# A change to a kernel

A Trainium2 kernel in Tile for eight cores. Each change is traced through the code before it is run; then its result is given, and at the end why.

## The inputs

The reference program's inputs, by name, type and shape, before any split over the cores:

~~~text
x: bfloat16 [2708, 512]
adj: bfloat16 [2708, 2708]
L0_gnn_W: bfloat16 [512, 512]
L0_gnn_b: bfloat16 [512]
L2_gnn_W_sa: bfloat16 [512, 512]
L2_gnn_a_sa: bfloat16 [1, 1024]
L2_gnn_W_gcnb: bfloat16 [512, 512]
L2_gnn_b_gcnb: bfloat16 [512]
L2_gnn_Wa: bfloat16 [1, 1024]
L2_gnn_ba: bfloat16 [1]
L2_gnn_Wb: bfloat16 [1, 1024]
L2_gnn_bb: bfloat16 [1]
L3_gnn_weight: bfloat16 [512, 512]
~~~

## The kernel

This version passes the check below.

~~~python
import math
from concourse import bass, mybir
from concourse.kernels.custom_comms.operand import DstId, remote_transfer
from concourse.libnrt import PhysicalAddress, get_dma_mask_from_physical, logical_to_physical_core_id
BF = mybir.dt.bfloat16
F16 = mybir.dt.float16
F32 = mybir.dt.float32
A = mybir.AluOpType
AF = mybir.ActivationFunctionType
N = 2708
D = 512
NT = 22
OWN = 339
ROWS = [(0, 128), (128, 128), (256, 83)]
PIECES = [(0, 8), (8, 16), (16, 22)]
E_SHIFT = 64.0
def kt(t):
    return 128 if t < 16 else 112 if t < NT - 1 else 100
def k0(t):
    return 128 * t if t < 16 else 2048 + 112 * (t - 16)
def input_shard_spec():
    return {}
def kernel(tc, ins, outs):
    nc = tc.nc
    x, adj, out = ins["x"], ins["adj"], outs[0]
    groups = [list(range(8))]
    from contextlib import ExitStack
    with ExitStack() as es:
        cpool = es.enter_context(tc.sbuf_pool(name="const", bufs=1))
        wk = es.enter_context(tc.sbuf_pool(name="work", bufs=2))
        pp = es.enter_context(tc.psum_pool(name="ps", bufs=8))
        def const(shape, dt, name):
            return cpool.tile(shape, dt, name=name)
        def bank(dt=F32):
            return pp.tile([128, 512 if dt == F32 else 1024], dt, name="bank", tag="bank")
        yg = cpool.tile([128, NT, D], F16, name="yg", tag="yg")
        x1g = cpool.tile([128, NT, D], F16, name="x1g", tag="x1g")
        x2g = const([128, NT, D], F16, "x2g")
        bag = const([128, NT, D], BF, "bag")
        srg = const([128, NT], F32, "srg")
        ces = ExitStack()
        cc = ces.enter_context(
            tc.collective(
                replica_groups=groups,
                shared_outs=[yg[:], x1g[:], x2g[:], bag[:], srg[:]],
                sems=15,
            )
        )
        sem_i = [0]
        E = mybir.EngineType
        es.enter_context(tc.manual_schedule(engines={E.PE, E.DVE, E.Activation, E.Pool, E.SP}))
        def gather(dst, src, p, width):
            nonlocal cc
            sem = cc.sems[sem_i[0]]
            sem_i[0] += 1
            t0, t1 = PIECES[p]
            q, m = (16, 128) if p < 2 else (14, 84)
            d = dst[: 8 * q, t0:t1, :] if width > 1 else dst[: 8 * q, t0:t1]
            pat = "R (c q) f -> S (q R) c f" if width > 1 else "R (c q) f -> S (q R) (c f)"
            inc = cc.remote_dma_broadcast_einops(d, src[:m], remote_sem=sem, repeat=pat, sizes={"q": q})
            cc.wait_inc(sem, inc, acquire=[d])
        warm = const([128, 1], F32, "warm")
        w0n = cpool.tile([128, 4, D], BF, name="w0n", tag="wn")
        nc.scalar.dma_start(out=w0n[:], in_=ins["L0_gnn_W"][:].rearrange("(t p) f -> p t f", p=128))
        pid = nc.sync.partition_id()
        pid = nc.s_assert_within(nc.sync.snap(pid), 0, 7)
        lrow = nc.s_assert_within(nc.sync.snap(pid - (pid // 4) * 4 + 2704), 2704, 2707)
        av = adj[0:2704, :].rearrange("(m r) f -> r m f", r=8)
        xv = x[0:2704, :].rearrange("(m r) f -> r m f", r=8)
        natall = cpool.tile([128, 3, N], BF, name="natall", tag="nat")
        nat = [natall[:, i, :] for i in range(3)]
        xo = [cpool.tile([128, D], BF, name=f"xo{i}", tag=f"xo{i}") for i in range(3)]
        for i, (o, n) in enumerate(ROWS):
            m = min(n, 338 - o)
            if i < 2:
                nc.sync.dma_start(out=xo[i][:m], in_=xv[bass.ds(pid, 1), o : o + m, :])
            if i == 1:
                nc.sync.dma_start(out=xo[2][:82], in_=xv[bass.ds(pid, 1), 256:338, :])
                nc.sync.dma_start(out=xo[2][82:83], in_=x[bass.ds(lrow, 1), :])
            nc.sync.dma_start(out=nat[i][:m], in_=av[bass.ds(pid, 1), o : o + m, :])
            if m < n:
                nc.sync.dma_start(out=nat[i][m:n], in_=adj[bass.ds(lrow, 1), :])
        nc.vector.memset(warm[:], 0.0)
        nc.scalar.activation(warm[:], warm[:], AF.Sqrt)
        identb = const([128, 128], BF, "identb")
        nc.gpsimd.memset(identb[:], 0.0)
        nc.gpsimd.affine_select(
            out=identb[:], in_=identb[:], pattern=[[-1, 128]], compare_op=A.not_equal, fill=1.0, base=0,
            channel_multiplier=1,
        )
        identh = const([128, 128], F16, "identh")
        nc.gpsimd.tensor_copy(identh[:], identb[:])
        onesh = const([128, 128], F16, "onesh")
        nc.vector.memset(onesh[:], 1.0)
        ones16 = const([128, 1], F16, "ones16")
        nc.vector.memset(ones16[:], 16.0)
        eps = const([128, 1], F32, "eps")
        nc.vector.memset(eps[:], 1e-5)
        nhalf = const([128, 1], F32, "nhalf")
        nc.gpsimd.memset(nhalf[:], -0.5)
        nc.vector.memset(srg[:], 0.0)
        adjT = const([128, NT, OWN], BF, "adjT")
        nc.gpsimd.memset(adjT[96:128, 16:22, :], 0.0)
        def last_rows(w, rhs, between):
            o, n = ROWS[2]
            sT = wk.tile([128, 4, 83], F16, name="sT", tag="sT", bufs=1)
            def turn(f):
                nc.tensor.transpose(tr[:n, f * 128 : f * 128 + 128], sT[:, f, :], identh[:])
            for f in range(4):
                av = bank()
                for t in range(NT):
                    k = kt(t)
                    nc.tensor.matmul(
                        av[:, :n], rhs[:k, t, f * 128 : f * 128 + 128], w[:k, t, o : o + n],
                        start=t == 0, stop=t == NT - 1,
                    )
                nc.scalar.copy(sT[:, f, :], av[:, :n])
            between()
            tr = bank(F16)
            for f in range(4):
                turn(f)
            return tr
        def zt():
            return wk.tile([128, D], F32, name="z", tag="z", bufs=4)
        def small(name, w=1):
            return wk.tile([128, w], F32, name=name, tag=name, bufs=4)
        def rpow(dst, src):
            nc.gpsimd.tensor_tensor(dst, src, nhalf[: src.shape[0]], A.pow)
        def w3_half(h):
            pb = bank(BF)
            for k in range(2):
                f = 2 * h + k
                for o in range(4):
                    c = k * 512 + o * 128
                    nc.tensor.transpose(pb[:, c : c + 128], w3n[:, o, f * 128 : f * 128 + 128], identb[:])
            return pb
        pbw = bank()
        for _ in range(7):
            nc.tensor.matmul(
                pbw[:], onesh[:], onesh[:].unsqueeze(1).broadcast_to([128, 4, 128]), start=True, stop=True
            )
        w0t = cpool.tile([128, 4, D], BF, name="w0t", tag="wt")
        incT = const([128, NT, OWN], F16, "incT")
        scr = incT[:, 0:8, :].rearrange("p a b -> p (a b)")[:, 0:N]
        rs3 = const([128, 3], F32, "rs3")
        d3 = const([128, 3], F32, "d3")
        c3 = const([128, 3], F32, "c3")
        nc.vector.memset(c3[:], 1.0)
        nc.vector.memset(rs3[:], 1.0)
        dd = [d3[:, i : i + 1] for i in range(3)]
        ys = [cpool.tile([128, D], F16, name=f"ys{i}", tag=f"ys{i}") for i in range(3)]
        nc.gpsimd.memset(ys[2][64:96], 0.0)
        xT = cpool.tile([128, 4, OWN], BF, name="xT", tag="xT")
        act_copy, dve_copy = nc.scalar.copy, nc.vector.tensor_copy
        def nat_transposes(i, a, b, eng):
            o, n = ROWS[i]
            pb = bank(BF)
            for t in range(a, b):
                k = kt(t)
                c = (t - a) * 128
                nc.tensor.transpose(pb[:k, c : c + n], nat[i][:n, k0(t) : k0(t) + k], identb[:n, :n])
            pv = pb[:].rearrange("p (a b) -> p a b", a=8)
            if b < NT:
                eng(adjT[:, a:b, o : o + n], pv[:, : b - a, :n])
            else:
                eng(adjT[:112, a : b - 1, o : o + n], pv[:112, : b - 1 - a, :n])
                eng(adjT[:100, b - 1, o : o + n], pv[:100, b - 1 - a, :n])
        def count(i):
            n = ROWS[i][1]
            nc.vector.tensor_scalar(scr[:n], nat[i][:n], 0.0, 0.0, A.is_gt, A.add, accum_out=c3[:n, i : i + 1])
        rsa = const([128, 1], F32, "rsa")
        def row_sum(i):
            n = ROWS[i][1]
            h = 1120 if i == 0 else 0
            if h:
                nc.scalar.activation(scr[:n, :h], nat[i][:n, :h], AF.Copy, accum_out=rsa[:n])
            nc.vector.tensor_scalar(
                scr[:n, h:], nat[i][:n, h:], 1.0, 1.0, A.mult, A.add, accum_out=rs3[:n, i : i + 1]
            )
            if h:
                nc.vector.tensor_tensor(rs3[:n, i : i + 1], rs3[:n, i : i + 1], rsa[:n], A.add)
            rpow(dd[i][:n], rs3[:n, i : i + 1])
        def x_transposes(i, eng):
            o, n = ROWS[i]
            pb = bank(BF)
            for f in range(4):
                nc.tensor.transpose(pb[:, f * 128 : f * 128 + n], xo[i][:n, f * 128 : f * 128 + 128], identb[:n, :n])
            eng(xT[:, :, o : o + n], pb[:, 0:512].rearrange("p (a b) -> p a b", a=4)[:, :, 0:n])
        yacc = [None] * 3
        def y_matmul(i):
            o, n = ROWS[i]
            yacc[i] = bank()
            for f in range(4):
                nc.tensor.matmul(yacc[i][:n], xT[:, f, o : o + n], w0t[:, f, :], start=f == 0, stop=f == 3)
        def y_out(i):
            n = ROWS[i][1]
            nc.scalar.activation(ys[i][:n], yacc[i][:n], AF.Identity, scale=dd[i][:n])
            gather(yg, ys[i], i, D)
        for h, eng in ((0, dve_copy), (1, dve_copy)):
            pb = bank(BF)
            for k in range(2):
                f = 2 * h + k
                for o in range(4):
                    c = k * 512 + o * 128
                    nc.tensor.transpose(pb[:, c : c + 128], w0n[:, o, f * 128 : f * 128 + 128], identb[:])
            eng(w0t[:, 2 * h : 2 * h + 2, :], pb[:].rearrange("p (a b) -> p a b", a=2))
        x_transposes(0, act_copy)
        y_matmul(0)
        row_sum(0)
        x_transposes(1, dve_copy)
        x_transposes(2, dve_copy)
        y_out(0)
        b0b = const([128, D], BF, "b0b")
        junk = const([1, 16], F16, "junk")
        nc.sync.dma_start(out=junk[:, 0:8], in_=ys[0][0:1, 0:8])
        nc.sync.dma_start(out=b0b[:], in_=ins["L0_gnn_b"][:].unsqueeze(0).broadcast_to([128, D]))
        nat_transposes(0, 0, 8, act_copy)
        row_sum(1)
        nat_transposes(0, 8, 16, dve_copy)
        y_matmul(1)
        nat_transposes(0, 16, 22, act_copy)
        y_out(1)
        nat_transposes(1, 0, 8, dve_copy)
        y_matmul(2)
        row_sum(2)
        nat_transposes(1, 8, 16, act_copy)
        nat_transposes(1, 16, 22, dve_copy)
        y_out(2)
        acc0 = [bank() for _ in range(2)] + [None]
        def rows_t(acc, w, rhs, i, ts):
            o, n = ROWS[i]
            for t in ts:
                k = kt(t)
                nc.tensor.matmul(acc[:n], w[:k, t, o : o + n], rhs[:k, t, :], start=t == 0, stop=t == NT - 1)
        def part_rows(acc, w, rhs, i, p):
            rows_t(acc, w, rhs, i, range(*PIECES[p]))
        part_rows(acc0[0], adjT, yg, 0, 0)
        nat_transposes(2, 0, 8, act_copy)
        count(0)
        count(1)
        nat_transposes(2, 8, 16, dve_copy)
        nat_transposes(2, 16, 22, act_copy)
        part_rows(acc0[1], adjT, yg, 1, 0)
        nc.sync.dma_start(out=junk[:, 8:16], in_=ys[2][0:1, 0:8])
        alb = const([128, 2, D], BF, "alb")
        nc.sync.dma_start(
            out=alb[:],
            in_=ins["L2_gnn_a_sa"][:].rearrange("a (k f) -> a k f", k=2).broadcast_to([128, 2, D]),
        )
        wsa = const([128, 4, D], BF, "wsa")
        nc.sync.dma_start(out=wsa[:], in_=ins["L2_gnn_W_sa"][:].rearrange("(t p) f -> p t f", p=128))
        wg = const([128, 4, D], BF, "wg")
        nc.sync.dma_start(out=wg[:], in_=ins["L2_gnn_W_gcnb"][:].rearrange("(t p) f -> p t f", p=128))
        w3n = cpool.tile([128, 4, D], BF, name="w3n", tag="wn")
        nc.sync.dma_start(out=w3n[:], in_=ins["L3_gnn_weight"][:].rearrange("(t p) f -> p t f", p=128))
        wab1 = const([128, 4, 2], BF, "wab1")
        wab2 = const([128, 2, D], BF, "wab2")
        bab = const([128, 2], BF, "bab")
        bgb = const([128, D], BF, "bgb")
        nc.sync.dma_start(out=bgb[:], in_=ins["L2_gnn_b_gcnb"][:].unsqueeze(0).broadcast_to([128, D]))
        for k, (w, b) in enumerate([("L2_gnn_Wa", "L2_gnn_ba"), ("L2_gnn_Wb", "L2_gnn_bb")]):
            with nc.allow_non_contiguous_dma(reason="small weight column"):
                nc.sync.dma_start(
                    out=wab1[:, :, k], in_=ins[w][0, 0:D].rearrange("(t p) -> p t", p=128)
                )
            nc.sync.dma_start(out=wab2[:, k, :], in_=ins[w][:, D : 2 * D].broadcast_to([128, D]))
            nc.sync.dma_start(out=bab[:, k : k + 1], in_=ins[b][:].unsqueeze(0).broadcast_to([128, 1]))
        def stats(z, n):
            st = small("st", 6)
            mv = small("mv", 2)
            nc.vector.bn_stats(st[:n], z[:n])
            nc.vector.bn_aggr(mv[:n], st[:n])
            return mv
        def std_of(mv, n):
            sd = small("sd")
            nc.scalar.activation(sd[:n], mv[:n, 1:2], AF.Sqrt, bias=eps[:n])
            return sd
        def rstd_of(mv, n):
            ve = small("ve")
            rs = small("rs")
            nc.vector.tensor_scalar(ve[:n], mv[:n, 1:2], 1e-5, None, A.add)
            rpow(rs[:n], ve[:n])
            return rs
        part_rows(acc0[0], adjT, yg, 0, 1)
        rows_t(acc0[0], adjT, yg, 0, range(16, 19))
        h3 = const([128, 3], F32, "h3")
        id3 = const([128, 3], F32, "id3")
        ideg = [id3[:, i : i + 1] for i in range(3)]
        hb = const([128, OWN], F16, "hb")
        pre = [cpool.tile([128, D], F32, name=f"pre{i}", tag=f"pre{i}") for i in range(3)]
        def pre_row(i):
            n = ROWS[i][1]
            nc.gpsimd.tensor_tensor(pre[i][:n], xo[i][:n], b0b[:n], A.add)
        def pre_row2(i):
            n = ROWS[i][1]
            dy = zt()
            nc.scalar.activation(dy[:n], ys[i][:n], AF.Identity, scale=dd[i][:n])
            nc.gpsimd.tensor_tensor(pre[i][:n], pre[i][:n], dy[:n], A.add)
        def inc_mask(a, b):
            s = (slice(None), slice(a, b), slice(None))
            nc.vector.tensor_scalar(incT[s], adjT[s], 0.0, None, A.is_gt)
        def inc_mul(a, b):
            s = (slice(None), slice(a, b), slice(None))
            nc.vector.tensor_tensor(
                incT[s], incT[s], hb[:].unsqueeze(1).broadcast_to([128, b - a, OWN]), A.mult
            )
        def inc_add(a, b, eng=nc.vector):
            s = (slice(None), slice(a, b), slice(None))
            eng.tensor_tensor(incT[s], incT[s], adjT[s], A.add)
        count(2)
        for i in range(3):
            pre_row(i)
        pre_row2(0)
        cm = const([128, 3], F32, "cm")
        nc.vector.tensor_scalar(cm[:], c3[:], 1e-24, None, A.max)
        nc.gpsimd.tensor_tensor(h3[:], cm[:], nhalf[:].broadcast_to([128, 3]), A.pow)
        pre_row2(1)
        pre_row2(2)
        inc_mask(0, 8)
        hc = const([128, 3], F32, "hc")
        nc.vector.tensor_scalar(hc[:], h3[:], 60000.0, None, A.min)
        pbh = bank()
        for i, (o, n) in enumerate(ROWS):
            dg = wk.tile([128, 128], F16, name="dgh", tag="dgh", bufs=8)
            nc.vector.tensor_scalar(dg[:n, :n], identb[:n, :n], hc[:n, i : i + 1], None, A.mult)
            nc.tensor.matmul(pbh[:, o : o + n], onesh[:n, :], dg[:n, :n], start=True, stop=True)
        rows_t(acc0[0], adjT, yg, 0, range(19, 22))
        nc.scalar.copy(hb[:], pbh[:, :OWN])
        inc_mask(8, 22)
        x1 = [cpool.tile([128, D], F16, name=f"x1_{i}", tag=f"x1_{i}") for i in range(3)]
        nc.gpsimd.memset(x1[2][64:96], 0.0)
        vcol = const([128, 4, 2], F32, "vcol")
        vb = const([128, 2, D], F16, "vb")
        def v_product(j):
            k, f = 1 - j // 4, j % 4
            pr = wk.tile([128, D], F32, name="vprod", tag="vprod", bufs=2)
            nc.gpsimd.tensor_tensor(pr[:], wsa[:, f, :], alb[:, k, :], A.mult)
            nc.scalar.activation(pr[:], pr[:], AF.Copy, accum_out=vcol[:, f, k : k + 1])
        def l0_end(i, fill, vs=()):
            n = ROWS[i][1]
            z = zt()
            nc.vector.scalar_tensor_tensor(z[:n], acc0[i][:n, :D], dd[i][:n], pre[i][:n], A.mult, A.add)
            mv = stats(z, n)
            sd = std_of(mv, n)
            for v in vs:
                v_product(v)
            fill()
            rs = small("rs")
            nc.vector.reciprocal(rs[:n], sd[:n])
            nc.vector.tensor_scalar(x1[i][:n], z[:n], mv[:n, 0:1], rs[:n], A.subtract, A.mult)
            gather(x1g, x1[i], i, D)
        inc_mul(0, 4)
        v_product(0)
        l0_end(0, lambda: inc_mul(4, 7), (1, 2))
        inc_mul(7, 8)
        inc_add(0, 4)
        part_rows(acc0[1], adjT, yg, 1, 1)
        part_rows(acc0[1], adjT, yg, 1, 2)
        v_product(3)
        l0_end(1, lambda: inc_add(4, 7), (4, 5))
        inc_add(7, 8)
        inc_mul(8, 16)
        for t in range(12, 16):
            inc_add(t, t + 1, nc.gpsimd)
        acc1 = [bank() for _ in range(2)] + [None]
        acc0[2] = last_rows(adjT, yg, lambda: rows_t(acc1[0], incT, x1g, 0, range(0, 4)))
        rows_t(acc1[0], incT, x1g, 0, range(4, 8))
        part_rows(acc1[1], incT, x1g, 1, 0)
        vdiag = {}
        def v_diag(k):
            for f in range(4):
                dg = wk.tile([128, 128], F16, name="dgh", tag="dgh", bufs=8)
                nc.gpsimd.tensor_tensor(dg[:], identb[:], vcol[:, f, k : k + 1].broadcast_to([128, 128]), A.mult)
                vdiag[k, f] = dg
        l0_end(2, lambda: inc_add(8, 12))
        part_rows(acc1[0], incT, x1g, 0, 1)
        rows_t(acc1[1], incT, x1g, 1, range(8, 12))
        v_product(6)
        v_product(7)
        inc_mul(16, 22)
        inc_add(16, 22)
        v_diag(1)
        v_diag(0)
        dg1 = const([128, 3], F32, "dg1")
        nc.vector.tensor_tensor(dg1[:], c3[:], h3[:], A.mult)
        nc.vector.scalar_tensor_tensor(dg1[:], rs3[:], -1.0, dg1[:], A.add, A.add)
        nc.vector.reciprocal(id3[:], dg1[:])
        scr2 = const([128, D], F16, "scr2")
        x2 = [const([128, D], F16, f"x2_{i}") for i in range(3)]
        sl = [const([128, 1], F32, f"sl{i}") for i in range(3)]
        sr = [const([128, 1], F32, f"sr{i}") for i in range(3)]
        nc.gpsimd.memset(x2[2][64:96], 0.0)
        nc.gpsimd.memset(sr[2][64:96], 0.0)
        slb = const([128, OWN], F16, "slb")
        cl = const([128, 3], F32, "cl")
        nc.gpsimd.memset(cl[:], 1.0)
        xd = [const([128, 2], F32, f"xd{i}") for i in range(3)]
        def dot(i, row, dst):
            n = ROWS[i][1]
            nc.vector.scalar_tensor_tensor(scr2[:n], x2[i][:n], 1.0, row[:n], A.mult, A.mult, accum_out=dst)
        diag = {}
        def sl_slow(i):
            n = ROWS[i][1]
            pr = wk.tile([128, D], F32, name="vprod", tag="vprod", bufs=2)
            nc.gpsimd.tensor_tensor(pr[:n], x2[i][:n], vb[:n, 0, :], A.mult)
            nc.scalar.activation(pr[:n], pr[:n], AF.Copy, accum_out=sl[i][:n])
        def sl_diag(i, eng):
            n = ROWS[i][1]
            dg = wk.tile([128, 128], F16, name="dgs", tag="dgs", bufs=3)
            eng.tensor_tensor(dg[:n, :n], identb[:n, :n], sl[i][:n].broadcast_to([n, n]), A.mult)
            diag[i] = dg
        def sr_dot(i):
            n = ROWS[i][1]
            dot(i, vb[:, 1, :], sr[i][:n])
        def l1_end(i, fill=None):
            n = ROWS[i][1]
            z = zt()
            nc.vector.scalar_tensor_tensor(z[:n], acc1[i][:n, :D], ideg[i][:n], x1[i][:n], A.mult, A.add)
            mv = stats(z, n)
            sd = std_of(mv, n)
            if fill:
                fill()
            rs = small("rs")
            nc.vector.reciprocal(rs[:n], sd[:n])
            nc.vector.tensor_scalar(x2[i][:n], z[:n], mv[:n, 0:1], rs[:n], A.subtract, A.mult)
            gather(x2g, x2[i], i, D)
        def l1_xd(i, k):
            n = ROWS[i][1]
            xdr = small("xdr")
            dot(i, wab2[:, k, :], xdr[:n])
            nc.vector.tensor_scalar(xd[i][:n, k : k + 1], xdr[:n], bab[:n, k : k + 1], 0.5, A.add, A.mult)
        mnz = cpool.tile([128, NT, OWN], F16, name="mnz", tag="nat")
        def mnz_part(a, b):
            nc.vector.tensor_scalar(mnz[:, a:b, :], adjT[:, a:b, :], 0.0, None, A.not_equal)
        mnz_part(0, 22)
        part_rows(acc1[0], incT, x1g, 0, 2)
        rows_t(acc1[1], incT, x1g, 1, range(12, 16))
        for k in (1, 0):
            pb = bank()
            for f in range(4):
                nc.tensor.matmul(pb[:, f * 128 : f * 128 + 128], onesh[:], vdiag[k, f][:], start=True, stop=True)
            nc.scalar.copy(vb[:, k, :], pb[:])
        l1_end(0)
        part_rows(acc1[1], incT, x1g, 1, 2)
        l1_end(1, lambda: sr_dot(0))
        gather(srg, sr[0], 0, 1)
        gacc = [bank() for _ in range(4)]
        GT = cpool.tile([128, 4, OWN], F16, name="GT", tag="GT")
        def g_part(f, p):
            g_t(f, range(*PIECES[p]))
        def g_t(f, ts):
            for t in ts:
                k = kt(t)
                nc.tensor.matmul(
                    gacc[f][:, :OWN], x2g[:k, t, f * 128 : f * 128 + 128], adjT[:k, t, :],
                    start=t == 0, stop=t == NT - 1,
                )
        acc1[2] = last_rows(incT, x1g, lambda: g_t(0, range(0, 3)))
        g_t(0, range(3, 8))
        for f in range(1, 3):
            g_part(f, 0)
        g_t(3, range(0, 4))
        sl_slow(0)
        def fill2():
            sl_slow(1)
            sr_dot(1)
        l1_end(2, fill2)
        dot(2, vb[:, 0, :], sl[2][:83])
        sl_diag(2, nc.vector)
        sl_diag(0, nc.gpsimd)
        sl_diag(1, nc.gpsimd)
        gather(srg, sr[1], 1, 1)
        sr_dot(2)
        gather(srg, sr[2], 2, 1)
        nc.scalar.activation(warm[:], warm[:], AF.Exp)
        pbs = bank()
        def sl_row(i):
            o, n = ROWS[i]
            nc.tensor.matmul(pbs[:, o : o + n], onesh[:n, :], diag[i][:n, :n], start=True, stop=True)
        for i in range(3):
            sl_row(i)
        nc.scalar.copy(slb[:], pbs[:, :OWN])
        g_t(3, range(4, 8))
        eT = incT
        srs = const([128, NT], F32, "srs")
        es2 = const([128, 2, OWN], F32, "es2")
        def e_shift(p):
            a, b = PIECES[p]
            nc.vector.tensor_scalar(srs[:, a:b], srg[:, a:b], -0.01, math.log(E_SHIFT), A.mult, A.add)
        def e_pair(t0):
            k = kt(t0)
            for t in (t0, t0 + 1):
                u = wk.tile([128, OWN], F16, name="u", tag="u", bufs=6)
                nc.vector.tensor_scalar(u[:k], slb[:k], srg[:k, t : t + 1], 0.0, A.add, A.max)
                nc.scalar.activation(eT[:k, t, :], u[:k], AF.Exp, bias=srs[:k, t : t + 1], scale=-0.99)
        def e_mask(t0):
            k = kt(t0)
            s = (slice(0, k), slice(t0, t0 + 2), slice(None))
            nc.vector.tensor_tensor(eT[s], eT[s], mnz[s], A.mult)
            if t0 == 0:
                nc.gpsimd.tensor_copy(es2[:], eT[s])
            else:
                nc.gpsimd.tensor_tensor(es2[:k], es2[:k], eT[s], A.add)
        def gt_out(f):
            nc.vector.tensor_copy(GT[:, f, :], gacc[f][:, :OWN])
        e_shift(0)
        e_pair(0)
        e_pair(2)
        e_mask(0)
        e_pair(4)
        e_mask(2)
        e_pair(6)
        e_mask(4)
        for f in range(4):
            g_part(f, 1)
        e_shift(1)
        e_pair(8)
        e_mask(6)
        e_pair(10)
        e_mask(8)
        e_pair(12)
        e_mask(10)
        e_pair(14)
        for f in range(4):
            g_part(f, 2)
        e_shift(2)
        gt_out(0)
        e_pair(16)
        gt_out(1)
        e_pair(18)
        e_mask(12)
        gt_out(2)
        gt_out(3)
        e_pair(20)
        e_mask(14)
        e_mask(16)
        e_mask(18)
        e_mask(20)
        bwt = cpool.tile([128, 4, D], BF, name="bwt", tag="wt")
        tb = [cpool.tile([128, D], F32, name=f"tb{i}", tag=f"pre{i}") for i in range(3)]
        aa = const([128, 2, 3], F32, "aa")
        ET = cpool.tile([128, 4, OWN], F16, name="ET", tag="xT")
        x3 = [cpool.tile([128, D], F16, name=f"x3_{i}", tag=f"ys{i}") for i in range(3)]
        bas = [cpool.tile([128, D], BF, name=f"bas{i}", tag=f"x1_{i}") for i in range(3)]
        nc.gpsimd.memset(bas[2][64:96], 0.0)
        xb = [None] * 3
        pbb = bank()
        def l2_b(i):
            o, n = ROWS[i]
            xb[i] = bank()
            for f in range(4):
                nc.tensor.matmul(xb[i][:n], GT[:, f, o : o + n], wg[:, f, :], start=f == 0, stop=f == 3)
            for f in range(4):
                nc.tensor.matmul(
                    pbb[:n, 2 * i : 2 * i + 2], GT[:, f, o : o + n], wab1[:, f, :], start=f == 0, stop=f == 3
                )
            nc.scalar.copy(tb[i][:n], xb[i][:n])
        def l2_gates():
            nc.vector.memset(aa[:], 0.0)
            for i in range(3):
                n = ROWS[i][1]
                for k in range(2):
                    nc.scalar.activation(
                        aa[:n, k, i : i + 1], pbb[:n, 2 * i + k : 2 * i + k + 1], AF.Tanh,
                        bias=xd[i][:n, k : k + 1], scale=0.5,
                    )
            nc.vector.tensor_scalar(aa[:], aa[:], 0.5, 0.5, A.mult, A.add)
        def l2_bias():
            for i in range(3):
                n = ROWS[i][1]
                bga = zt()
                nc.scalar.activation(bga[:n], bgb[:n], AF.Identity, scale=aa[:n, 1, i : i + 1])
                nc.vector.scalar_tensor_tensor(tb[i][:n], tb[i][:n], aa[:n, 1, i : i + 1], bga[:n], A.mult, A.add)
        for i in range(3):
            l2_b(i)
        eshb = wk.tile([128, 1024], F16, name="esh", tag="vprod", bufs=2)
        esh = eshb[:, 0 : 2 * OWN].rearrange("p (a b) -> p a b", a=2)
        s3 = const([128, 3], F32, "s3")
        nc.gpsimd.memset(s3[:], 1.0)
        def e_sums():
            esb = bank()
            for i, (o, n) in enumerate(ROWS):
                for h in range(2):
                    nc.tensor.matmul(
                        esb[:n, i : i + 1], esh[:, h, o : o + n], ones16[:], start=h == 0, stop=h == 1
                    )
            nc.vector.tensor_tensor(s3[:, 0:2], esb[:, 0:2], cl[:, 0:2], A.mult)
            nc.vector.tensor_tensor(s3[:83, 2:3], esb[:83, 2:3], cl[:83, 2:3], A.mult)
            nc.vector.tensor_scalar(s3[:], s3[:], 1e-5 * E_SHIFT, None, A.add)
            nc.vector.reciprocal(s3[:], s3[:])
            nc.vector.tensor_tensor(s3[:], s3[:], cl[:], A.mult)
            nc.vector.tensor_tensor(s3[:], s3[:], aa[:, 0, :], A.mult)
        def e_rows(i, hooks):
            o, n = ROWS[i]
            for f in range(4):
                acc = bank()
                for t in range(NT):
                    k = kt(t)
                    nc.tensor.matmul(
                        acc[:, :n], x2g[:k, t, f * 128 : f * 128 + 128], eT[:k, t, o : o + n],
                        start=t == 0, stop=t == NT - 1,
                    )
                nc.scalar.copy(ET[:, f, o : o + n], acc[:, :n])
                hook = hooks.get((i, f))
                if hook:
                    hook()
        vv = [None] * 3
        xa = [None] * 3
        zz = [None] * 3
        def l2_mm(i):
            o, n = ROWS[i]
            xa[i] = bank()
            for f in range(4):
                nc.tensor.matmul(xa[i][:n], ET[:, f, o : o + n], wsa[:, f, :], start=f == 0, stop=f == 3)
        def l2_v(i):
            n = ROWS[i][1]
            vv[i] = zt()
            nc.vector.scalar_tensor_tensor(vv[i][:n], xa[i][:n], s3[:n, i : i + 1], tb[i][:n], A.mult, A.add)
            nc.scalar.activation(vv[i][:n], vv[i][:n], AF.Tanh, scale=0.5)
        def l2_end(i):
            o, n = ROWS[i]
            z = vv[i]
            nc.vector.scalar_tensor_tensor(z[:n], z[:n], 0.5, x2[i][:n], A.mult, A.add)
            mv = stats(z, n)
            nc.vector.tensor_scalar(bas[i][:n], z[:n], mv[:n, 0:1], None, A.is_gt)
            gather(bag, bas[i], i, D)
            zz[i] = (z, mv)
        def l2_norm(i):
            n = ROWS[i][1]
            z, mv = zz[i]
            rs = rstd_of(mv, n)
            nc.vector.tensor_scalar(x3[i][:n], z[:n], mv[:n, 0:1], rs[:n], A.subtract, A.mult)
        def e_first():
            for i in range(3):
                for k in range(2):
                    l1_xd(i, k)
        def e_gates():
            for i in range(3):
                m = ROWS[i][1]
                nc.scalar.activation(cl[:m, i : i + 1], sl[i][:m], AF.Exp, scale=-0.01)
            l2_gates()
            nc.vector.tensor_scalar(esh, es2[:], 0.0625, None, A.mult)
        def e_out(i):
            l2_v(i)
            l2_end(i)
        hooks = {
            (0, 0): e_first, (0, 2): e_gates, (0, 3): l2_bias, (1, 0): e_sums, (1, 1): lambda: e_out(0),
            (2, 0): lambda: e_out(1),
        }
        e_rows(0, hooks)
        l2_mm(0)
        e_rows(1, hooks)
        wtr = [w3_half(0)]
        l2_mm(1)
        e_rows(2, hooks)
        wtr.append(w3_half(1))
        l2_mm(2)
        e_out(2)
        for h in range(2):
            nc.scalar.activation(bwt[:, 2 * h : 2 * h + 2, :], wtr[h][:].rearrange("p (a b) -> p a b", a=2), AF.Sign)
        for i in range(3):
            l2_norm(i)
        nc.scalar.activation(warm[:], warm[:], AF.Sqrt)
        ces.close()
        og = [yg[:, 0:8, :].bitcast(BF), yg[:, 8:16, :].bitcast(BF), x1g[:, 0:8, :].bitcast(BF)]
        cc = es.enter_context(
            tc.collective(replica_groups=groups, shared_outs=[yg[:], x1g[:]], sems=3, stream="out")
        )
        def send_rows(i, src):
            n = ROWS[i][1]
            for arm in tc.SwitchCoreId([E.Pool], n=256):
                rank = arm.logical % 8
                base = arm.logical - rank
                phys = [logical_to_physical_core_id(base + r, arm.node_id_4, trn_type="TRN2") for r in range(8)]
                assert phys[rank] == arm.pa.phys
                masks = [get_dma_mask_from_physical(p, phys[0]) for p in phys]
                pa = PhysicalAddress.from_phys(phys[0])
                cc.remote_dma_fused(
                    [
                        remote_transfer(
                            dst_ids=[DstId(rid=pa.rid, pnc=pa.pnc)],
                            dma_engine_mask=masks[rank],
                            remote_sem=cc.sems[i].sem,
                            src=src[:n],
                            dst=og[i][:n, rank, :],
                        )
                    ]
                )
                if rank == 0:
                    cc.wait_inc(cc.sems[i], sum(bin(m).count("1") for m in masks), acquire=[og[i][:n]])
        BT = cpool.tile([128, 4, OWN], F16, name="BT", tag="GT")
        accs = {}
        def l3_part(i, pieces):
            for f in range(4):
                l3_f(i, f, pieces)
        def l3_f(i, f, pieces):
                o, n = ROWS[i]
                if (i, f) not in accs:
                    accs[i, f] = bank()
                acc = accs[i, f]
                for p in pieces:
                    for t in range(*PIECES[p]):
                        k = kt(t)
                        nc.tensor.matmul(
                            acc[:, :n], bag[:k, t, f * 128 : f * 128 + 128], adjT[:k, t, o : o + n],
                            start=t == 0, stop=t == NT - 1,
                        )
                if 2 in pieces:
                    nc.scalar.copy(BT[:, f, o : o + n], acc[:, :n])
        def l3_end(i):
            o, n = ROWS[i]
            z = zt()
            cuts = [0, 128, 320, 512] if i == 2 else [0, 512]
            nh = len(cuts) - 1
            st = wk.tile([128, 3, 6], F32, name="st2", tag="st2", bufs=2)
            mv = small("mv", 2)
            for h in range(nh):
                ps = bank()
                c = slice(cuts[h], cuts[h + 1])
                w = cuts[h + 1] - cuts[h]
                for f in range(4):
                    nc.tensor.matmul(ps[:n, :w], BT[:, f, o : o + n], bwt[:, f, c], start=f == 0, stop=f == 3)
                nc.vector.scalar_tensor_tensor(z[:n, c], ps[:n, :w], 0.0, x3[i][:n, c], A.max, A.add)
                nc.vector.bn_stats(st[:n, h, :], z[:n, c])
            nc.vector.bn_aggr(mv[:n], st[:n, :nh, :])
            sd = std_of(mv, n)
            rs = small("rs")
            nc.vector.reciprocal(rs[:n], sd[:n])
            zo = cpool.tile([128, D], BF, name=f"zo{i}", tag=f"xo{i}")
            nc.vector.tensor_scalar(zo[:n], z[:n], mv[:n, 0:1], rs[:n], A.subtract, A.mult)
            send_rows(i, zo)
            m = min(n, 338 - o)
            nc.sync.dma_start(
                out=out[8 * o : 8 * (o + m), :].rearrange("(p r) f -> p r f", r=8), in_=og[i][:m]
            )
            if m < n:
                nc.scalar.dma_start(out=out[8 * (o + m) : N, :].unsqueeze(0), in_=og[i][m:n, 0:4, :])
        l3_part(0, [0])
        l3_part(0, [1])
        l3_part(1, [0])
        l3_part(0, [2])
        l3_f(1, 0, [1, 2])
        l3_end(0)
        for f in range(1, 4):
            l3_f(1, f, [1, 2])
        l3_f(2, 0, [0, 1])
        l3_end(1)
        l3_f(2, 0, [2])
        for f in range(1, 4):
            l3_f(2, f, [0, 1, 2])
        l3_end(2)
~~~

## The check

Each version is built for the chip and then run in the instruction-level simulator with its race detector on. The run must end, and the outputs must be finite and agree with the reference within bounds. A version can fail by a data race, a semaphore race, a deadlock, NaN or inf, wrong values, a read of memory that it has not written, or a refusal by the build. The simulator fills memory that was never written with NaN and refuses most reads of bytes that still belong to an earlier tile. Tile gives a tile its slot at its first write; tiles of one tag take their slots in the order in which the code first writes them, while other ready work may be reordered; a deadlock over slots is found when the kernel is built. The race detector takes semaphore waits and drains, with what follows from them, as order. Queue order serves between TensorE's matmuls and transposes, except in the row-tile case below; on another engine it does not order a compute instruction's write after an earlier compute instruction's read, whatever the distance. It also counts as data races, when nothing orders them, two engines on one PSUM bank and 32-partition quadrant, reads included; two matmuls from different row tiles of one tiling mode into one bank and quadrant; and two Pool instructions in which different Q7 cores both read or both write the same 16 partitions, the cores being counted from each operand's start partition. A wait on an engine's compute instruction covers its earlier compute instructions. Most reads of SBUF or PSUM bytes last written under another tensor's name are refused, padding included.

## Change 1, to the kernel above

~~~diff
--- before.py
+++ after.py
@@ -284,6 +284,7 @@
         part_rows(acc0[0], adjT, yg, 0, 1)
         rows_t(acc0[0], adjT, yg, 0, range(16, 19))
         h3 = const([128, 3], F32, "h3")
+        junkf = const([1, 4], F32, "junkf")
         id3 = const([128, 3], F32, "id3")
         ideg = [id3[:, i : i + 1] for i in range(3)]
         hb = const([128, OWN], F16, "hb")
@@ -349,10 +350,8 @@
             nc.vector.reciprocal(rs[:n], sd[:n])
             nc.vector.tensor_scalar(x1[i][:n], z[:n], mv[:n, 0:1], rs[:n], A.subtract, A.mult)
             gather(x1g, x1[i], i, D)
-        inc_mul(0, 4)
-        v_product(0)
-        l0_end(0, lambda: inc_mul(4, 7), (1, 2))
-        inc_mul(7, 8)
+        l0_end(0, lambda: inc_mul(0, 4), (0, 1, 2))
+        inc_mul(4, 8)
         inc_add(0, 4)
         part_rows(acc0[1], adjT, yg, 1, 1)
         part_rows(acc0[1], adjT, yg, 1, 2)
@@ -435,12 +434,12 @@
         mnz_part(0, 22)
         part_rows(acc1[0], incT, x1g, 0, 2)
         rows_t(acc1[1], incT, x1g, 1, range(12, 16))
+        l1_end(0)
         for k in (1, 0):
             pb = bank()
             for f in range(4):
                 nc.tensor.matmul(pb[:, f * 128 : f * 128 + 128], onesh[:], vdiag[k, f][:], start=True, stop=True)
             nc.scalar.copy(vb[:, k, :], pb[:])
-        l1_end(0)
         part_rows(acc1[1], incT, x1g, 1, 2)
         l1_end(1, lambda: sr_dot(0))
         gather(srg, sr[0], 0, 1)
@@ -645,13 +644,13 @@
             l2_end(i)
         hooks = {
             (0, 0): e_first, (0, 2): e_gates, (0, 3): l2_bias, (1, 0): e_sums, (1, 1): lambda: e_out(0),
-            (2, 0): lambda: e_out(1),
         }
         e_rows(0, hooks)
         l2_mm(0)
         e_rows(1, hooks)
         wtr = [w3_half(0)]
         l2_mm(1)
+        e_out(1)
         e_rows(2, hooks)
         wtr.append(w3_half(1))
         l2_mm(2)
@@ -707,34 +706,63 @@
                         )
                 if 2 in pieces:
                     nc.scalar.copy(BT[:, f, o : o + n], acc[:, :n])
-        def l3_end(i):
-            o, n = ROWS[i]
-            z = zt()
-            cuts = [0, 128, 320, 512] if i == 2 else [0, 512]
-            nh = len(cuts) - 1
-            st = wk.tile([128, 3, 6], F32, name="st2", tag="st2", bufs=2)
-            mv = small("mv", 2)
-            for h in range(nh):
-                ps = bank()
-                c = slice(cuts[h], cuts[h + 1])
-                w = cuts[h + 1] - cuts[h]
-                for f in range(4):
-                    nc.tensor.matmul(ps[:n, :w], BT[:, f, o : o + n], bwt[:, f, c], start=f == 0, stop=f == 3)
-                nc.vector.scalar_tensor_tensor(z[:n, c], ps[:n, :w], 0.0, x3[i][:n, c], A.max, A.add)
-                nc.vector.bn_stats(st[:n, h, :], z[:n, c])
-            nc.vector.bn_aggr(mv[:n], st[:n, :nh, :])
-            sd = std_of(mv, n)
-            rs = small("rs")
-            nc.vector.reciprocal(rs[:n], sd[:n])
-            zo = cpool.tile([128, D], BF, name=f"zo{i}", tag=f"xo{i}")
-            nc.vector.tensor_scalar(zo[:n], z[:n], mv[:n, 0:1], rs[:n], A.subtract, A.mult)
-            send_rows(i, zo)
+        def store(i):
+            o, n = ROWS[i]
             m = min(n, 338 - o)
             nc.sync.dma_start(
                 out=out[8 * o : 8 * (o + m), :].rearrange("(p r) f -> p r f", r=8), in_=og[i][:m]
             )
             if m < n:
                 nc.scalar.dma_start(out=out[8 * (o + m) : N, :].unsqueeze(0), in_=og[i][m:n, 0:4, :])
+        def l3_end(i):
+            o, n = ROWS[i]
+            z = zt()
+            cuts = [0, 128, 320, 512] if i == 2 else [0, 512]
+            nh = len(cuts) - 1
+            st = wk.tile([128, 3, 6], F32, name="st2", tag="st2", bufs=2)
+            mv = small("mv", 2)
+            pss = [bank() for _ in range(nh)]
+            def mm(h, fs):
+                for f in fs:
+                    nc.tensor.matmul(
+                        pss[h][:n, : cuts[h + 1] - cuts[h]], BT[:, f, o : o + n], bwt[:, f, cuts[h] : cuts[h + 1]],
+                        start=f == 0, stop=f == 3,
+                    )
+            def zst(h):
+                c = slice(cuts[h], cuts[h + 1])
+                nc.vector.scalar_tensor_tensor(
+                    z[:n, c], pss[h][:n, : cuts[h + 1] - cuts[h]], 0.0, x3[i][:n, c], A.max, A.add
+                )
+            def bst(h):
+                nc.vector.bn_stats(st[:n, h, :], z[:n, cuts[h] : cuts[h + 1]])
+            if nh == 1:
+                mm(0, range(4))
+                zst(0)
+                bst(0)
+            else:
+                mm(0, range(3))
+                mm(1, range(3))
+                mm(0, [3])
+                mm(1, [3])
+                mm(2, range(4))
+                zst(0)
+                zst(1)
+                bst(0)
+                zst(2)
+                bst(1)
+                bst(2)
+            nc.vector.bn_aggr(mv[:n], st[:n, :nh, :])
+            sd = std_of(mv, n)
+            if i:
+                nc.sync.dma_start(out=junkf[0:1, i : i + 1], in_=sd[0:1, 0:1])
+                store(i - 1)
+            rs = small("rs")
+            nc.vector.reciprocal(rs[:n], sd[:n])
+            zo = cpool.tile([128, D], BF, name=f"zo{i}", tag=f"xo{i}")
+            nc.vector.tensor_scalar(zo[:n], z[:n], mv[:n, 0:1], rs[:n], A.subtract, A.mult)
+            send_rows(i, zo)
+            if i == 2:
+                store(2)
         l3_part(0, [0])
         l3_part(0, [1])
         l3_part(1, [0])
~~~

### Trace

1. The diff, in order.
   - Hunk 1 adds `junkf`, an SBUF const [1, 4] F32.
   - Hunk 2 drops the early `inc_mul(0, 4)` and `v_product(0)`. Both go into `l0_end(0, ...)`, followed by `inc_mul(4, 8)`. Touched: `incT`, `vcol`, tag `vprod` (2 slots).
   - Hunk 3 moves `l1_end(0)` ahead of the two `vb` banks. Touched: `acc1[0]`, `x2`, `vb`, tag `bank`.
   - Hunk 4 takes `e_out(1)` out of the `(2, 0)` hook and places it after `l2_mm(1)`. Touched: `xa[1]`, `bas[1]`, tag `z`, the `bag` gather.
   - Hunk 5 splits `store` out of `l3_end`, gives row 2 three banks at once with interleaved matmuls, adds a DMA from `sd` to `junkf`, and delays `store(i - 1)` into `l3_end(i)`.

2. `incT` coverage in hunk 2. Old multiplies before `inc_add(0, 4)`: 0-4, 4-7, 7-8. New: `inc_mul(0, 4)` as the fill, then `inc_mul(4, 8)`. Each of tiles 0 to 7 is multiplied once. `inc_add(0, 4)` then follows all of tiles 0-3, and the later `inc_add(4, 7)` and `inc_add(7, 8)` follow `inc_mul(4, 8)` on VectorE. Masks 0-8 and 8-22 and the `hb` copy are printed earlier. Values are unchanged.

3. Do the `vprod` slots lock up? `l0_end(0)` now runs `std_of`, then v_product 0, 1, 2. ScalarE order: sd, copy v0, copy v1, copy v2. Pool writes pr0 and pr1 into the two slots; pr2 needs the release of pr0, so it waits for ScalarE's copy of v0, which stands behind sd. sd waits for VectorE `bn_aggr`, which needs `acc0[0]` and `pre[0]`. `pre[0]` comes from `pre_row` and `pre_row2(0)`, earlier Pool work, and `acc0[0]` ended with `rows_t(..., range(19, 22))`. Nothing in that chain waits on pr2, and the x1 gather follows it. There is no cycle. Products 0 to 7 are each still called once: 0, 1, 2; 3; 4, 5; 6, 7.

4. Hunk 3. `l1_end(0)` reads `acc1[0]`, whose last tiles come from `part_rows(acc1[0], incT, x1g, 0, 2)`, printed two lines above. It also reads `ideg[0]` and `x1[0]`, both set earlier. Is `vb` needed inside it? It has no fill, so no. The first VectorE reader of `vb` is `sr_dot(0)`, the fill of `l1_end(1)`, after the copies. On ScalarE, sd of row 0 now stands ahead of the two `vb` copies; it waits only for VectorE statistics. TensorE's `vdiag` matmuls need the Pool products of `v_diag`, issued earlier. The order of first writes in the tag is the same. This closes.

5. Semaphore indices: `gather` takes `cc.sems[sem_i[0]]` by call order. The order stays yg 0,1,2; x1g 0,1,2; x2g 0, x2g 1, srg 0, x2g 2, srg 1, srg 2; bag 0,1,2. Index 14 is the last of 15. Every core shares the order, so no increment changes its meaning.

6. Hunk 4. `e_out(1)` needs `xa[1]`, `s3`, `tb[1]` and `x2[1]`. `l2_mm(1)` has just been issued, `e_sums` ran in hook `(1, 0)`, and `l2_bias` ran in `(0, 3)`. ScalarE now has Tanh of row 1 before the `ET` copy of (2, 0). Could TensorE stall on banks behind that copy? The Tanh waits for VectorE `l2_v(1)`, which waits for `l2_mm(1)`, already ahead in TensorE's queue and fed by `ET` copies of row 1 that precede the Tanh. No loop. Tag `z` receives its tiles in the same order, three `bga` then vv 0, 1, 2, with four slots; at most vv 0-2 stay live until `l2_norm`. Tag `mv` likewise has four slots for three live tiles.

7. Banks in hunk 5. At `l3_end(2)` the tiles still possibly held are `accs[2, f]`, four of them, each released by its `BT` copy on ScalarE, and the bank of `l3_end(1)`, released by its `scalar_tensor_tensor`. Three more make eight at worst. First writes go pss[0], pss[1], pss[2], matching the list order.

8. Interleaved accumulation: `mm(0, range(3))`, `mm(1, range(3))`, `mm(0, [3])`, `mm(1, [3])`. Does the second group's start clear the first's bits? The Trainium skill's PSUM page says `first_mm` clears only the 2 KiB bank that holds the output, on the written quadrants. pss[0] and pss[1] are separate bank-sized tiles, widths 128 and 192 fp32, so group 0 still accumulates at f=3. Coverage: cuts 0-128, 128-320, 320-512; each gets f = 0 to 3 with start at 0 and stop at 3.

9. VectorE order for row 2: zst(0), zst(1), bst(0), zst(2), bst(1), bst(2). Each bst(h) follows zst(h), and `bn_aggr` follows all three, reading `st[:n, :3, :]`. Reads of a bank occur after its own stop; TensorE is then writing another bank, so no collision. Waits between dependent operations are generated from tile accesses. For nh = 1 the sequence is the old one.

10. The new DMA: `junkf[0:1, i : i + 1]` from `sd[0:1, 0:1]`, F32 to F32, 4 bytes, SBUF to SBUF on SP, so no cast and no PSUM. Columns 1 and 2 are written once each and never read. `sd` partition 0 is written by the Sqrt activation before it. VectorE's `reciprocal` only reads `sd` as well. Tag `sd` has four slots and the DMA is a tracked reader, so reuse waits for it.

11. Stores. i=1 calls `store(0)`; i=2 calls `store(1)`, then `store(2)` at the end. All three rows go out once, the last with its `m < n` piece from partition 82. Acquisition order: send 0, store 0, send 1, store 1, send 2, store 2, so each `wait_inc(..., acquire=[og[i][:n]])` still stands before the only reader of that `og`. Can SP's delay hang another core? SP waits for sd of row i, which depends on `bag` and this core's own compute. Nothing in `send_rows` needs a store done, since `og[0]`, `og[1]` and `og[2]` are disjoint: yg 0-8, yg 8-16, x1g 0-8. No cycle across cores.

12. Weighing: no step leaves an open fault. The riskiest new access is the delayed read of `og[i - 1]` by `store`, closed by `cc.wait_inc(cc.sems[i], ...)` in the preceding `send_rows(i - 1)`; next is the pair of open groups in `l3_end(2)`, closed by separate banks. How the builder places the acquire wait is not printed, but its order relative to the reader is unchanged. The forecast is that the version passes.

Verdict before the run: it passes the check (chance of passing: 89 in 100).

### Result

The version passed the check.

## Why change 1 passed

A near version produced NaN or inf:

~~~text
concourse.bass_interp.WorkerFailure: Worker process crashed during simulation: 4 (exit code 1)
Worker 4 raised bass_rust.NonfiniteError: sd_2503 has 1 nan elements, 50%
~~~

From that version to this one:

~~~diff
--- before.py
+++ after.py
@@ -212,5 +212,5 @@
         y_out(0)
         b0b = const([128, D], BF, "b0b")
-        junk = const([1, 32], F16, "junk")
+        junk = const([1, 16], F16, "junk")
         nc.sync.dma_start(out=junk[:, 0:8], in_=ys[0][0:1, 0:8])
         nc.sync.dma_start(out=b0b[:], in_=ins["L0_gnn_b"][:].unsqueeze(0).broadcast_to([128, D]))
@@ -285,4 +285,5 @@
         rows_t(acc0[0], adjT, yg, 0, range(16, 19))
         h3 = const([128, 3], F32, "h3")
+        junkf = const([1, 4], F32, "junkf")
         id3 = const([128, 3], F32, "id3")
         ideg = [id3[:, i : i + 1] for i in range(3)]
@@ -754,5 +755,5 @@
             sd = std_of(mv, n)
             if i:
-                nc.sync.dma_start(out=junk[0:1, 8 * i : 8 * i + 2], in_=sd[0:1, 0:1].bitcast(F16))
+                nc.sync.dma_start(out=junkf[0:1, i : i + 1], in_=sd[0:1, 0:1])
                 store(i - 1)
             rs = small("rs")
~~~

The new DMA reads `sd[0:1, 0:1]`, an F32 standard deviation from the Sqrt activation, into `junkf[0:1, i : i + 1]`, also F32. The simulator therefore judges the word as the number it is, and that number is finite.

The near version read the same four bytes as `sd[0:1, 0:1].bitcast(F16)`. One F32 word became two F16 elements. Its message, `sd_2503 has 1 nan elements, 50%`, fits exactly: one of two elements failed, and it names `sd`. Likely the lower half failed, since it holds only mantissa bits, which can form an F16 with all exponent bits set and a nonzero fraction. The upper half would need a huge F32 exponent. The message shows neither the half nor the bytes.

The deciding rule comes from the message together with the code: finiteness is tested under the dtype through which the operand is accessed. `junkf = const([1, 4], F32, "junkf")` supplies a destination that needs no bitcast. Columns 1 and 2 are written and nothing reads them; nothing reads the columns of `junk` that the near version wrote either, so its NaN could not have reached `out`. A copy between equal dtypes needs no cast, so the near version's fault looks like a matter of the check; a chip run is not run.

The delayed stores hold too: each `og` row still carries its own `acquire=[og[i][:n]]`.

The trace in hindsight. The forecast was right. Step 10 decided it: "F32 to F32, 4 bytes" is the property that separates this version from the one that failed, though the step used it only to exclude a cast and did not ask how the bytes would be judged for finiteness. Step 12 ranked the delayed `og` read as riskiest, while the near run broke at the `sd` read. The same step left the placement of the acquire wait open. `cc.wait_inc` holds no engine by itself; later accesses of the acquired buffer on this core wait for the count, so `store(i - 1)`, which comes after `send_rows(i - 1)` in the code, waits however late it is issued. The pass also settles, for the check, the three-bank interleave and the slot doubts of steps 3, 6 and 7.

To carry over. When a DMA is added only to time or order other work, check the dtype through which it reads its source: a bitcast of a finite F32 word to F16 can show the simulator a NaN, even if nothing uses the copy.
